# Prefetching the indirect gathers of the next edge tile in both attention passes

A Trainium2 kernel in raw Bass, reviewed for correctness before it was run.

## The reference

~~~python
import numpy as np
import jax
import jax.numpy as jnp
def _softmax(x, axis=-1):
    return jax.nn.softmax(x, axis=axis)
def _gelu(x):
    return jax.nn.gelu(x, approximate=True)
def _silu(x):
    return jax.nn.silu(x)
def _sigmoid(x):
    return jax.nn.sigmoid(x)
def _layernorm(x, axis=-1, eps=1e-05):
    m = jnp.mean(x, axis=axis, keepdims=True)
    v = jnp.var(x, axis=axis, keepdims=True)
    return (x - m) / jnp.sqrt(v + eps)
def _scatter_add(tgt, idx, src, axis=0):
    return tgt.at[idx].add(src)
def _segment_sum(src, seg, n):
    return jax.ops.segment_sum(src, seg, n)
kernel_name = 'mk_gnn_resnorm_d1_gnn_r8_258065'
def setup_inputs(seed: int=0):
    np.random.seed(seed)
    _w = jnp.asarray
    def _rec_inputs():
        import jax
        import jax.numpy as jnp
        _gk = jax.random.key(seed)
        x = -0.0003713 + 1 * jax.random.normal(jax.random.fold_in(_gk, 1), (6250, 256), jnp.float32)
        src = jax.random.randint(jax.random.fold_in(_gk, 2), (100000,), 0, 6250, jnp.int32)
        dst = jax.random.randint(jax.random.fold_in(_gk, 3), (100000,), 0, 6250, jnp.int32)
        _o = jnp.argsort(dst, stable=True)
        src = src[_o]
        dst = dst[_o]
        edge_type_5 = jax.random.randint(jax.random.fold_in(_gk, 12), (100000,), 0, 5, jnp.int32)
        return (x, src, dst, edge_type_5)
    x, src, dst, edge_type_5 = _rec_inputs()
    def _L0_gnn_setup():
        import jax, jax.numpy as jnp
        import numpy as np
        N = 6250
        E = 100000
        IN = 256
        HEADS = 4
        OUT = 64
        R = 5
        HD = HEADS * OUT
        key = jax.random.key(seed)
        ks = jax.random.split(key, 10)
        x = jax.random.normal(ks[0], (N, IN), jnp.float32)
        src = jax.random.randint(ks[1], (E,), 0, N, jnp.int32)
        dst = jax.random.randint(ks[2], (E,), 0, N, jnp.int32)
        edge_index = jnp.stack([src, dst])
        edge_type = jax.random.randint(ks[3], (E,), 0, R, jnp.int32)
        wlim = float(np.sqrt(6.0 / (IN + HD)))
        blim = float(1.0 / np.sqrt(IN))
        Wq = jax.random.uniform(ks[4], (R, IN, HD), jnp.float32, -wlim, wlim)
        Wk = jax.random.uniform(ks[5], (R, IN, HD), jnp.float32, -wlim, wlim)
        Wv = jax.random.uniform(ks[6], (R, IN, HD), jnp.float32, -wlim, wlim)
        bq = jax.random.uniform(ks[7], (R, HD), jnp.float32, -blim, blim)
        bk = jax.random.uniform(ks[8], (R, HD), jnp.float32, -blim, blim)
        bv = jax.random.uniform(ks[9], (R, HD), jnp.float32, -blim, blim)
        bias = jnp.zeros((HD,), jnp.float32)
        return {'x': x, 'edge_index': edge_index, 'edge_type': edge_type, 'Wq': Wq, 'bq': bq, 'Wk': Wk, 'bk': bk, 'Wv': Wv, 'bv': bv, 'bias': bias}
    _L0_gnn_all = _L0_gnn_setup()
    _L0_gnn_in = {k: v for k, v in _L0_gnn_all.items() if k in ('Wq', 'bq', 'Wk', 'bk', 'Wv', 'bv', 'bias')}
    del _L0_gnn_all
    return {'x': x, 'src': src, 'dst': dst, 'edge_type_5': edge_type_5, 'L0_gnn_Wq': _L0_gnn_in['Wq'], 'L0_gnn_bq': _L0_gnn_in['bq'], 'L0_gnn_Wk': _L0_gnn_in['Wk'], 'L0_gnn_bk': _L0_gnn_in['bk'], 'L0_gnn_Wv': _L0_gnn_in['Wv'], 'L0_gnn_bv': _L0_gnn_in['bv'], 'L0_gnn_bias': _L0_gnn_in['bias']}
def reference(x, src, dst, edge_type_5, L0_gnn_Wq, L0_gnn_bq, L0_gnn_Wk, L0_gnn_bk, L0_gnn_Wv, L0_gnn_bv, L0_gnn_bias):
    import jax
    import jax.numpy as jnp
    def _L0_gnn_ref(x, edge_index, edge_type, Wq, bq, Wk, bk, Wv, bv, bias):
        import jax, jax.numpy as jnp
        import numpy as np
        N = 6250
        E = 100000
        IN = 256
        HEADS = 4
        OUT = 64
        R = 5
        HD = HEADS * OUT
        scale = OUT ** (-0.5)
        Q = (jnp.einsum('nc,rch->rnh', x, Wq) + bq[:, None, :]).reshape(R, N, HEADS, OUT)
        K = (jnp.einsum('nc,rch->rnh', x, Wk) + bk[:, None, :]).reshape(R, N, HEADS, OUT)
        V = (jnp.einsum('nc,rch->rnh', x, Wv) + bv[:, None, :]).reshape(R, N, HEADS, OUT)
        src, dst = (edge_index[0], edge_index[1])
        q_i = Q[edge_type, dst]
        k_j = K[edge_type, src]
        v_j = V[edge_type, src]
        score = jnp.sum(q_i * k_j, axis=-1) * scale
        seg = dst * R + edge_type
        m = jax.ops.segment_max(score, seg, num_segments=N * R)
        e = jnp.exp(score - m[seg])
        s = jax.ops.segment_sum(e, seg, num_segments=N * R)
        alpha = e / s[seg]
        out = jax.ops.segment_sum(v_j * alpha[..., None], dst, num_segments=N)
        return out.reshape(N, HD) + bias
    edge_index = jnp.stack([src, dst])
    x = _layernorm(x + _L0_gnn_ref(x, edge_index, edge_type_5, L0_gnn_Wq, L0_gnn_bq, L0_gnn_Wk, L0_gnn_bk, L0_gnn_Wv, L0_gnn_bv, L0_gnn_bias), axis=-1)
    return x
_drawn_inputs = setup_inputs
def setup_inputs(seed=0):
    import zlib
    import numpy as np
    out = dict(_drawn_inputs(seed))
    spreads = {'L0_gnn_bias': (0.0, 0.1)}
    factors = {'L0_gnn_bq': 3.653, 'L0_gnn_bk': 8.0}
    for name, (base, spread) in spreads.items():
        noise = np.random.default_rng([zlib.crc32(name.encode()), seed]).standard_normal(out[name].shape)
        drawn = base * np.exp(spread * noise) if base else spread * noise
        out[name] = jnp.asarray(drawn.astype(out[name].dtype))
    for name, factor in factors.items():
        out[name] = (out[name] * factor).astype(out[name].dtype)
    return out
~~~

## The kernel before

This version passed the check below.

~~~python
from contextlib import ExitStack
import concourse.bass as bass
from concourse import mybir
P = 128
def gnn_kernel(nc, x, src, dst, etype, Wq, bq, Wk, bk, Wv, bv, bias, out):
    f32, i32 = mybir.dt.float32, mybir.dt.int32
    ALU, ACT, AX = mybir.AluOpType, mybir.ActivationFunctionType, mybir.AxisListType
    N, C = x.shape
    R = Wq.shape[0]
    H, D = 4, C // 4
    E = src.shape[0]
    T = -(-E // P)
    FULL = E // T
    REST = E - FULL * T
    KC = C // P
    SEG = N * R
    TRASH = SEG + 1
    ROWS = -(-(TRASH + P) // (6 * P)) * 6 * P
    FILLS = 6
    W = C + H
    NT = -(-N // P)
    LASTN = N - (NT - 1) * P
    UNITS = 3 * R
    CH = 2 * C
    NCH = -(-UNITS // 2)
    NB = 4
    BIG = 3.0e38
    EPS = 1e-5
    SCALE = float(D) ** -0.5
    k_tab = nc.dram_tensor("k_tab", (SEG, C), f32).ap()
    v_tab = nc.dram_tensor("v_tab", (SEG, C), f32).ap()
    q_tab = nc.dram_tensor("q_tab", (SEG, C), f32).ap()
    max_tab = nc.dram_tensor("max_tab", (ROWS, H), f32).ap()
    sum_tab = nc.dram_tensor("sum_tab", (ROWS, W), f32).ap()
    sum_rows = sum_tab[0:SEG, :].rearrange("(n r) w -> n (r w)", r=R)
    tabs = [t.rearrange("(n r) c -> n (r c)", r=R) for t in (k_tab, v_tab, q_tab)]
    ctx = ExitStack()
    with ctx:
        def sb(name, shape, dt=f32):
            return ctx.enter_context(nc.sbuf_tensor(name, shape, dt))
        def pb(name, shape, dt=f32):
            return ctx.enter_context(nc.psum_tensor(name, shape, dt))
        def sem(name):
            return ctx.enter_context(nc.semaphore(name))
        w_sb = sb("w_sb", [P, KC, UNITS, C])
        b_sb = sb("b_sb", [P, UNITS, C])
        bias_sb = sb("bias_sb", [P, C])
        x_sb = sb("x_sb", [P, 2, C])
        xT_sb = sb("xT_sb", [P, KC, P])
        stage = sb("stage", [P, 2, UNITS * C])
        ident = sb("ident", [P, P])
        before = sb("before", [P, P])
        trash = sb("trash", [P, 1])
        part_i = sb("part_i", [P, 1], i32)
        low = sb("low", [P, ROWS // P * H])
        zero = sb("zero", [P, ROWS // P // FILLS * W])
        src_i = sb("src_i", [P, T], i32)
        dst_i = sb("dst_i", [P, T], i32)
        typ_i = sb("typ_i", [P, T], i32)
        typ_f = sb("typ_f", [P, T])
        tmp_f = sb("tmp_f", [P, T])
        seg_f = sb("seg_f", [P, T])
        ix_all = sb("ix_all", [P, T, 3], i32)
        scat_all = sb("scat_all", [P, T], i32)
        scores = sb("scores", [P, T, H])
        ix = sb("ix", [P, 4], i32)
        key = sb("key", [P, 1])
        kt = sb("kt", [P, C])
        qt = sb("qt", [P, C])
        prod = sb("prod", [P, C])
        eq = sb("eq", [P, P])
        pen = sb("pen", [P, P])
        junk = sb("junk", [P, P])
        dup = sb("dup", [P, 1])
        first = sb("first", [P, 1])
        scat_f = sb("scat_f", [P, 1])
        sc = sb("sc", [P, H])
        masked = sb("masked", [P, H, P])
        m_old = sb("m_old", [P, H])
        m_tile = sb("m_tile", [P, H])
        m_new = sb("m_new", [P, H])
        diff = sb("diff", [P, H])
        pay = sb("pay", [P, W])
        tot = sb("tot", [P, W])
        fin_in = sb("fin_in", [P, R, W])
        fin_x = sb("fin_x", [P, C])
        rden = sb("rden", [P, R, H])
        wnum = sb("wnum", [P, R, C])
        y = sb("y", [P, C])
        stats = sb("stats", [P, 6])
        mv = sb("mv", [P, 2])
        std = sb("std", [P, 1])
        eps_t = sb("eps_t", [P, 1])
        rstd = sb("rstd", [P, 1])
        o_sb = sb("o_sb", [P, C])
        xT_ps = pb("xT_ps", [P, KC * P])
        banks = [pb(f"proj_ps{i}", [P, CH]) for i in range(NB)]
        key_ps = pb("key_ps", [P, P])
        srow_ps = pb("srow_ps", [P, H, P])
        tot_ps = pb("tot_ps", [P, W])
        s_const = sem("s_const")
        s_pool = sem("s_pool")
        s_init = sem("s_init")
        s_w = sem("s_w")
        s_edges = sem("s_edges")
        s_x = [sem("s_x0"), sem("s_x1")]
        s_xT = sem("s_xT")
        s_xTc = sem("s_xTc")
        s_proj = sem("s_proj")
        s_bank = sem("s_bank")
        s_tab = [sem("s_tab0"), sem("s_tab1")]
        s_dve = sem("s_dve")
        s_ix = sem("s_ix")
        s_kt, s_qt, s_mt = sem("s_kt"), sem("s_qt"), sem("s_mt")
        s_key = sem("s_key")
        s_krow = sem("s_krow")
        s_sc = sem("s_sc")
        s_srow = sem("s_srow")
        s_mnew = sem("s_mnew")
        s_mout = sem("s_mout")
        s_chA = sem("s_chA")
        s_ixB = sem("s_ixB")
        s_vB, s_mB = sem("s_vB"), sem("s_mB")
        s_diff = sem("s_diff")
        s_exp = sem("s_exp")
        s_pay = sem("s_pay")
        s_tot = sem("s_tot")
        s_totc = sem("s_totc")
        s_add = sem("s_add")
        s_chB = sem("s_chB")
        s_fin, s_finx, s_var, s_std, s_o, s_out, s_chF = (sem("s_fin"), sem("s_finx"), sem("s_var"), sem("s_std"), sem("s_o"),
                                                  sem("s_out"), sem("s_chF"))
        class Chain:
            def __init__(self, eng, sem, base=0):
                self.eng, self.sem, self.base, self.n = eng, sem, base, 0
            def __call__(self, ins, apart=False):
                self.n += 1
                ins.then_inc(self.sem, 1)
                self.eng.wait_ge(self.sem, self.base + self.n)
                if apart:
                    self.eng.nop(nofuse=True)
        def signal(eng, ins, sem, value):
            ins.then_inc(sem, 1)
            eng.wait_ge(sem, value)
        def wait_apart(eng, sem, value):
            eng.wait_ge(sem, value)
            eng.nop(nofuse=True)
        block = ctx.enter_context(nc.Block())
        LA, LB, LF = 13, 2, 8
        @block.gpsimd
        def _(pool):
            c = Chain(pool, s_pool)
            c(nc.gpsimd.memset(ident[:], 0.0))
            c(nc.gpsimd.affine_select(out=ident[:], in_=ident[:], compare_op=ALU.not_equal, fill=1.0,
                                      base=0, pattern=[[-1, P]], channel_multiplier=1))
            c(nc.gpsimd.memset(before[:], 1.0))
            c(nc.gpsimd.affine_select(out=before[:], in_=before[:], compare_op=ALU.is_gt, fill=0.0,
                                      base=0, pattern=[[-1, P]], channel_multiplier=1))
            c(nc.gpsimd.iota(part_i[:], [[1, 1]], base=TRASH, channel_multiplier=1))
            nc.gpsimd.memset(eps_t[:], EPS).then_inc(s_const, 1)
            pool.wait_ge(s_init, 5)
            pool.dma_start(max_tab.rearrange("(p g) h -> p (g h)", p=P), low[:]).then_inc(s_mout, 16)
            for f in range(FILLS):
                pool.dma_start(sum_tab.rearrange("(p f g) w -> p f (g w)", p=P, f=FILLS)[:, f, :],
                               zero[:]).then_inc(s_add, 16)
            pool.wait_ge(s_tab[0], 48 * (NT // 2 + 1))
            pool.wait_ge(s_tab[1], 48 * (NT // 2))
            with pool.Fori(0, T) as t:
                wait_apart(pool, s_ix, t + 1)
                pool.indirect_dma_start(kt[:], None, k_tab,
                                        bass.IndirectOffsetOnAxis(ap=ix[:, 0:1], axis=0)).then_inc(s_kt, 16)
                pool.indirect_dma_start(qt[:], None, q_tab,
                                        bass.IndirectOffsetOnAxis(ap=ix[:, 1:2], axis=0)).then_inc(s_qt, 16)
                wait_apart(pool, s_mout, 16 * (t + 1))
                pool.indirect_dma_start(m_old[:], None, max_tab,
                                        bass.IndirectOffsetOnAxis(ap=ix[:, 2:3], axis=0)).then_inc(s_mt, 16)
                wait_apart(pool, s_mnew, t + 1)
                pool.indirect_dma_start(max_tab, bass.IndirectOffsetOnAxis(ap=ix[:, 3:4], axis=0),
                                        m_new[:], None).then_inc(s_mout, 16)
            with pool.Fori(0, T) as t:
                wait_apart(pool, s_ixB, t + 1)
                pool.indirect_dma_start(kt[:], None, v_tab,
                                        bass.IndirectOffsetOnAxis(ap=ix[:, 0:1], axis=0)).then_inc(s_vB, 16)
                pool.wait_ge(s_mout, 16 * (T + 1))
                pool.indirect_dma_start(m_old[:], None, max_tab,
                                        bass.IndirectOffsetOnAxis(ap=ix[:, 2:3], axis=0)).then_inc(s_mB, 16)
                wait_apart(pool, s_totc, t + 1)
                wait_apart(pool, s_add, 16 * (t + FILLS))
                pool.indirect_dma_start(sum_tab, bass.IndirectOffsetOnAxis(ap=ix[:, 3:4], axis=0),
                                        tot[:], None, compute_op=ALU.add).then_inc(s_add, 16)
        @block.sync
        def _(sp):
            for j, w in enumerate((Wk, Wv, Wq)):
                for k in range(KC):
                    sp.dma_start(w_sb[:, k, j * R:(j + 1) * R, :],
                                 w[:, k * P:(k + 1) * P, :].rearrange("r p c -> p r c")).then_inc(s_w, 16)
            for j, b in enumerate((bk, bv, bq)):
                sp.dma_start(b_sb[:, j * R:(j + 1) * R, :].rearrange("p r c -> p (r c)"),
                             b.rearrange("(o r) c -> o (r c)", o=1).broadcast_to([P, R * C])).then_inc(s_w, 16)
            sp.dma_start(bias_sb[:], bias.rearrange("(o c) -> o c", o=1).broadcast_to([P, C])).then_inc(s_w, 16)
            sp.wait_ge(s_init, 3)
            for a, v in ((src_i, src), (dst_i, dst), (typ_i, etype)):
                sp.dma_start(a[0:FULL, :], v[0:FULL * T].rearrange("(p t) -> p t", t=T)).then_inc(s_edges, 16)
                sp.dma_start(a[FULL:FULL + 1, 0:REST],
                             v[FULL * T:E].rearrange("(p t) -> p t", p=1)).then_inc(s_edges, 16)
            def load(t, n, slot, wait):
                if wait is not None:
                    sp.wait_ge(s_xT, wait)
                sp.dma_start(x_sb[0:n, slot, :], x[bass.ds(t * P, n), :]).then_inc(s_x[slot], 16)
            def store(t, n, slot):
                sp.wait_ge(s_bank, NB + NCH * (t + 1))
                for j in range(3):
                    sp.dma_start(tabs[j][bass.ds(t * P, n), :],
                                 stage[0:n, slot, j * R * C:(j + 1) * R * C]).then_inc(s_tab[slot], 16)
            load(0, P, 0, None)
            load(1, P, 1, None)
            with sp.Fori(0, NT // 2 - 1) as i:
                for u in range(2):
                    store(2 * i + u, P, u)
                    load(2 * i + u + 2, P, u, 2 * i + u + 1)
            store(NT - 3, P, 0)
            load(NT - 1, LASTN, 0, NT - 2)
            store(NT - 2, P, 1)
            store(NT - 1, LASTN, 0)
            sp.wait_ge(s_add, 16 * (T + FILLS))
            def finish(t, n):
                sp.wait_ge(s_o, t + 1)
                sp.dma_start(fin_in[0:n, :, :].rearrange("p r w -> p (r w)"),
                             sum_rows[bass.ds(t * P, n), :]).then_inc(s_fin, 16)
                sp.dma_start(fin_x[0:n, :], x[bass.ds(t * P, n), :]).then_inc(s_finx, 16)
                sp.wait_ge(s_o, t + 2)
                sp.dma_start(out[bass.ds(t * P, n), :], o_sb[0:n, :]).then_inc(s_out, 16)
                wait_apart(sp, s_out, 16 * (t + 1))
            with sp.Fori(0, NT - 1) as t:
                finish(t, P)
            finish(NT - 1, LASTN)
        @block.tensor
        def _(pe):
            pe.wait_ge(s_const, 1)
            pe.wait_ge(s_w, 16 * (3 * KC + 4))
            def project(t, n, slot, loads):
                pe.wait_ge(s_x[slot], loads)
                pe.wait_ge(s_xTc, t + 1)
                for k in range(KC):
                    last = nc.tensor.transpose(xT_ps[:, k * P:k * P + n], x_sb[0:n, slot, k * P:(k + 1) * P],
                                               ident[0:n, 0:n])
                last.then_inc(s_xT, 1)
                pe.wait_ge(s_xTc, t + 2)
                for c in range(NCH):
                    w = min(CH, UNITS * C - c * CH)
                    pe.wait_ge(s_bank, NCH * t + c + 1)
                    for k in range(KC):
                        last = nc.tensor.matmul(banks[c % NB][0:n, 0:w], xT_sb[:, k, 0:n],
                                                w_sb[:, k, :, :].rearrange("p u c -> p (u c)")[:, c * CH:c * CH + w],
                                                start=(k == 0), stop=(k == KC - 1))
                    last.then_inc(s_proj, 1)
            with pe.Fori(0, NT // 2) as i:
                for u in range(2):
                    project(2 * i + u, P, u, 16 * (i + 1))
            project(NT - 1, LASTN, 0, 16 * (NT // 2 + 1))
            with pe.Fori(0, T) as t:
                pe.wait_ge(s_key, t + 1)
                nc.tensor.transpose(key_ps[:], key[:, 0:1].broadcast_to([P, P]), ident[:]).then_inc(s_krow, 1)
                pe.wait_ge(s_sc, t + 1)
                for h in range(H):
                    last = nc.tensor.transpose(srow_ps[:, h, :], sc[:, h:h + 1].broadcast_to([P, P]), ident[:])
                last.then_inc(s_srow, 1)
            with pe.Fori(0, T) as t:
                pe.wait_ge(s_key, T + t + 1)
                nc.tensor.transpose(key_ps[:], key[:, 0:1].broadcast_to([P, P]), ident[:]).then_inc(s_krow, 1)
                pe.wait_ge(s_pay, t + 1)
                nc.tensor.matmul(tot_ps[:], eq[:], pay[:], start=True, stop=True).then_inc(s_tot, 1)
        @block.scalar
        def _(act):
            act.wait_ge(s_init, 5)
            def copy_xT(t, n):
                act.wait_ge(s_xT, t + 1)
                act.wait_ge(s_proj, NCH * t + NCH)
                nc.scalar.copy(xT_sb[:, :, 0:n], xT_ps[:, :].rearrange("p (k n) -> p k n", n=P)[:, :, 0:n]
                               ).then_inc(s_xTc, 1)
            with act.Fori(0, NT - 1) as t:
                copy_xT(t, P)
            copy_xT(NT - 1, LASTN)
            with act.Fori(0, T) as t:
                act.wait_ge(s_diff, t + 1)
                nc.scalar.activation(pay[:, C:W], diff[:], ACT.Exp).then_inc(s_exp, 1)
            with act.Fori(0, NT) as t:
                act.wait_ge(s_var, t + 1)
                nc.scalar.activation(std[:], mv[:, 1:2], ACT.Sqrt, bias=eps_t[:]).then_inc(s_std, 1)
        @block.vector
        def _(dve):
            nc.vector.memset(src_i[:], 0).then_inc(s_init, 1)
            nc.vector.memset(dst_i[:], N).then_inc(s_init, 1)
            nc.vector.memset(typ_i[:], 0).then_inc(s_init, 1)
            nc.vector.memset(low[:], -BIG).then_inc(s_init, 1)
            nc.vector.memset(zero[:], 0.0).then_inc(s_init, 1)
            nc.vector.memset(stage[:, 0, 0:1], 0.0).then_inc(s_bank, NB)
            nc.vector.memset(xT_sb[:, 0, 0:1], 0.0).then_inc(s_xTc, 1)
            nc.vector.memset(stage[:, 0, 1:2], 0.0).then_inc(s_proj, NCH)
            nc.vector.memset(mv[:], 0.0).then_inc(s_o, 1)
            nc.vector.memset(fin_in[:], 0.0)
            dve.wait_ge(s_const, 1)
            dve.wait_ge(s_w, 16 * (3 * KC + 4))
            def stage_tile(t, n, slot, stored):
                if stored is not None:
                    dve.wait_ge(s_tab[slot], stored)
                for c in range(NCH):
                    w = min(CH, UNITS * C - c * CH)
                    dve.wait_ge(s_proj, NCH * t + NCH + c + 1)
                    last = nc.vector.tensor_tensor(stage[0:n, slot, c * CH:c * CH + w], banks[c % NB][0:n, 0:w],
                                                   b_sb[0:n, :, :].rearrange("p u c -> p (u c)")[:, c * CH:c * CH + w],
                                                   ALU.add)
                    last.then_inc(s_bank, 1)
            stage_tile(0, P, 0, None)
            stage_tile(1, P, 1, None)
            with dve.Fori(1, NT // 2) as i:
                for u in range(2):
                    stage_tile(2 * i + u, P, u, 48 * i)
            stage_tile(NT - 1, LASTN, 0, 48 * (NT // 2))
            dve.wait_ge(s_edges, 16 * 6)
            c = Chain(dve, s_dve)
            c(nc.vector.tensor_copy(typ_f[:], typ_i[:]))
            c(nc.vector.tensor_copy(tmp_f[:], src_i[:]))
            c(nc.vector.scalar_tensor_tensor(out=tmp_f[:], in0=tmp_f[:], scalar=float(R), in1=typ_f[:],
                                             op0=ALU.mult, op1=ALU.add))
            c(nc.vector.tensor_copy(ix_all[:, :, 0], tmp_f[:]))
            c(nc.vector.tensor_copy(tmp_f[:], dst_i[:]))
            c(nc.vector.scalar_tensor_tensor(out=seg_f[:], in0=tmp_f[:], scalar=float(R), in1=typ_f[:],
                                             op0=ALU.mult, op1=ALU.add))
            c(nc.vector.tensor_scalar(tmp_f[:], seg_f[:], float(SEG - 1), None, ALU.min))
            c(nc.vector.tensor_copy(ix_all[:, :, 1], tmp_f[:]))
            c(nc.vector.tensor_copy(ix_all[:, :, 2], seg_f[:]))
            c(nc.vector.tensor_copy(trash[:], part_i[:]))
            def equal(c, t, turn):
                signal(dve, nc.vector.tensor_copy(key[:], seg_f[:, bass.ds(t, 1)]), s_key, turn + t + 1)
                dve.wait_ge(s_krow, turn + t + 1)
                c(nc.vector.tensor_scalar(eq[:], key_ps[:], key[:, 0:1], None, ALU.is_equal))
            with dve.Fori(0, T) as t:
                c = Chain(dve, s_chA, t * LA)
                signal(dve, nc.vector.tensor_copy(ix[:, 0:3], ix_all[:, bass.ds(t, 1), :].rearrange("p o c -> p (o c)")), s_ix, t + 1)
                equal(c, t, 0)
                c(nc.vector.tensor_tensor(junk[:], eq[:], before[:], ALU.mult))
                c(nc.vector.tensor_reduce(dup[:], junk[:], AX.X, ALU.max))
                c(nc.vector.tensor_tensor(first[:], trash[:], key[:], ALU.subtract))
                c(nc.vector.scalar_tensor_tensor(out=scat_f[:], in0=first[:], scalar=dup[:, 0:1], in1=key[:],
                                                 op0=ALU.mult, op1=ALU.add))
                c(nc.vector.tensor_copy(ix[:, 3:4], scat_f[:]))
                c(nc.vector.tensor_copy(scat_all[:, bass.ds(t, 1)], scat_f[:]))
                dve.wait_ge(s_kt, 16 * (t + 1))
                dve.wait_ge(s_qt, 16 * (t + 1))
                c(nc.vector.tensor_tensor(prod[:], kt[:], qt[:], ALU.mult))
                c(nc.vector.tensor_reduce(sc[:], prod[:].rearrange("p (h d) -> p h d", h=H), AX.X, ALU.add))
                c(nc.vector.tensor_scalar(sc[:], sc[:], SCALE, None, ALU.mult))
                signal(dve, nc.vector.tensor_copy(scores[:, bass.ds(t, 1), :].rearrange("p o h -> p (o h)"), sc[:]), s_sc, t + 1)
                c(nc.vector.tensor_scalar(pen[:], eq[:], 1.0, BIG, ALU.subtract, ALU.mult))
                dve.wait_ge(s_srow, t + 1)
                c(nc.vector.tensor_tensor(masked[:], srow_ps[:], pen[:, None, :].broadcast_to([P, H, P]), ALU.add))
                c(nc.vector.tensor_reduce(m_tile[:], masked[:], AX.X, ALU.max))
                dve.wait_ge(s_mt, 16 * (t + 1))
                signal(dve, nc.vector.tensor_tensor(m_new[:], m_tile[:], m_old[:], ALU.max), s_mnew, t + 1)
                dve.wait_ge(s_mout, 16 * (t + 2))
                assert c.n == LA, c.n
            with dve.Fori(0, T) as t:
                c = Chain(dve, s_chB, t * LB)
                c(nc.vector.tensor_copy(ix[:, 0:3], ix_all[:, bass.ds(t, 1), :].rearrange("p o c -> p (o c)")))
                signal(dve, nc.vector.tensor_copy(ix[:, 3:4], scat_all[:, bass.ds(t, 1)]), s_ixB, t + 1)
                equal(c, t, T)
                dve.wait_ge(s_mB, 16 * (t + 1))
                signal(dve, nc.vector.tensor_tensor(diff[:], scores[:, bass.ds(t, 1), :].rearrange("p o h -> p (o h)"),
                                          m_old[:], ALU.subtract), s_diff, t + 1)
                dve.wait_ge(s_exp, t + 1)
                dve.wait_ge(s_vB, 16 * (t + 1))
                signal(dve, nc.vector.tensor_tensor(pay[:, 0:C].rearrange("p (h d) -> p h d", h=H),
                                          kt[:].rearrange("p (h d) -> p h d", h=H),
                                          pay[:, C:W].unsqueeze(2).broadcast_to([P, H, D]), ALU.mult), s_pay, t + 1)
                dve.wait_ge(s_tot, t + 1)
                signal(dve, nc.vector.tensor_copy(tot[:], tot_ps[:]), s_totc, t + 1)
                dve.wait_ge(s_add, 16 * (t + FILLS + 1))
                assert c.n == LB, c.n
            def finish(t, n):
                c = Chain(dve, s_chF, t * LF)
                dve.wait_ge(s_fin, 16 * (t + 1))
                dve.wait_ge(s_finx, 16 * (t + 1))
                c(nc.vector.tensor_scalar(rden[0:n], fin_in[0:n, :, C:W], 1e-30, None, ALU.max))
                c(nc.vector.reciprocal(rden[0:n], rden[0:n]))
                for r in range(R):
                    last = nc.vector.tensor_tensor(wnum[0:n, r, :].rearrange("p (h d) -> p h d", h=H),
                                                   fin_in[0:n, r, 0:C].rearrange("p (h d) -> p h d", h=H),
                                                   rden[0:n, r, :].unsqueeze(2).broadcast_to([n, H, D]), ALU.mult)
                c(last)
                c(nc.vector.tensor_reduce(y[0:n, :], wnum[0:n].rearrange("p r c -> p c r"), AX.X, ALU.add))
                c(nc.vector.tensor_tensor(y[0:n, :], y[0:n, :], bias_sb[0:n, :], ALU.add))
                c(nc.vector.tensor_tensor(y[0:n, :], y[0:n, :], fin_x[0:n, :], ALU.add))
                c(nc.vector.bn_stats(stats[0:n, :], y[0:n, :]), apart=True)
                signal(dve, nc.vector.bn_aggr(mv[0:n, :], stats[0:n, :]), s_var, t + 1)
                dve.wait_ge(s_std, t + 1)
                c(nc.vector.reciprocal(rstd[0:n], std[0:n]))
                signal(dve, nc.vector.tensor_scalar(o_sb[0:n, :], y[0:n, :], mv[0:n, 0:1], rstd[0:n, 0:1],
                                          ALU.subtract, ALU.mult), s_o, t + 2)
                assert c.n == LF, c.n
            with dve.Fori(0, NT - 1) as t:
                finish(t, P)
            finish(NT - 1, LASTN)
_INS = ["x", "src", "dst", "edge_type_5", "L0_gnn_Wq", "L0_gnn_bq", "L0_gnn_Wk", "L0_gnn_bk", "L0_gnn_Wv",
        "L0_gnn_bv", "L0_gnn_bias"]
def kernel(**inputs):
    import numpy as np
    import concourse.bacc as bacc
    from concourse.bass_utils import run_bass_kernel_spmd as run
    nc = bacc.Bacc("TRN2", target_bir_lowering=False, num_devices=1)
    arrays = {f"in_{n}": np.ascontiguousarray(inputs[n]) for n in _INS}
    args = [nc.dram_tensor(n, a.shape, mybir.dt.from_np(a.dtype), kind="ExternalInput").ap()
            for n, a in arrays.items()]
    out = nc.dram_tensor("out_0", inputs["x"].shape, mybir.dt.float32, kind="ExternalOutput").ap()
    gnn_kernel(nc, *args, out)
    return run(nc, [arrays], core_ids=[0]).results[0]["out_0"]
~~~

## The change

The change issues the K/Q row gathers of the next edge tile (first pass) and the V/max row gathers of the next tile (second pass) before the current trip has fully retired. They then overlap the scatter into `max_tab` or `sum_tab` and the start of the next trip. Each gather set gets a prologue issue, index columns are refreshed one tile ahead, and a zeroed extra column in `ix_all` feeds the harmless gather after the last tile. The waits for the scatters move from the end of a trip to just before the index column and payload they protect are rewritten.

~~~diff
--- before.py
+++ after.py
@@ -59,9 +59,9 @@
         typ_i = sb("typ_i", [P, T], i32)
         typ_f = sb("typ_f", [P, T])
         tmp_f = sb("tmp_f", [P, T])
         seg_f = sb("seg_f", [P, T])
-        ix_all = sb("ix_all", [P, T, 3], i32)
+        ix_all = sb("ix_all", [P, T + 1, 3], i32)
         scat_all = sb("scat_all", [P, T], i32)
         scores = sb("scores", [P, T, H])
         ix = sb("ix", [P, 4], i32)
         key = sb("key", [P, 1])
@@ -110,8 +110,9 @@
         s_bank = sem("s_bank")
         s_tab = [sem("s_tab0"), sem("s_tab1")]
         s_dve = sem("s_dve")
         s_ix = sem("s_ix")
+        s_ixm = sem("s_ixm")
         s_kt, s_qt, s_mt = sem("s_kt"), sem("s_qt"), sem("s_mt")
         s_key = sem("s_key")
         s_krow = sem("s_krow")
         s_sc = sem("s_sc")
@@ -164,31 +165,42 @@
                 pool.dma_start(sum_tab.rearrange("(p f g) w -> p f (g w)", p=P, f=FILLS)[:, f, :],
                                zero[:]).then_inc(s_add, 16)
             pool.wait_ge(s_tab[0], 48 * (NT // 2 + 1))
             pool.wait_ge(s_tab[1], 48 * (NT // 2))
-            with pool.Fori(0, T) as t:
-                wait_apart(pool, s_ix, t + 1)
+            def gather_kq():
                 pool.indirect_dma_start(kt[:], None, k_tab,
                                         bass.IndirectOffsetOnAxis(ap=ix[:, 0:1], axis=0)).then_inc(s_kt, 16)
                 pool.indirect_dma_start(qt[:], None, q_tab,
                                         bass.IndirectOffsetOnAxis(ap=ix[:, 1:2], axis=0)).then_inc(s_qt, 16)
+            pool.wait_ge(s_ix, 1)
+            gather_kq()
+            with pool.Fori(0, T) as t:
                 wait_apart(pool, s_mout, 16 * (t + 1))
+                wait_apart(pool, s_ixm, t + 1)
                 pool.indirect_dma_start(m_old[:], None, max_tab,
                                         bass.IndirectOffsetOnAxis(ap=ix[:, 2:3], axis=0)).then_inc(s_mt, 16)
                 wait_apart(pool, s_mnew, t + 1)
                 pool.indirect_dma_start(max_tab, bass.IndirectOffsetOnAxis(ap=ix[:, 3:4], axis=0),
                                         m_new[:], None).then_inc(s_mout, 16)
-            with pool.Fori(0, T) as t:
-                wait_apart(pool, s_ixB, t + 1)
+                wait_apart(pool, s_ix, t + 2)
+                gather_kq()
+            def gather_vm():
                 pool.indirect_dma_start(kt[:], None, v_tab,
                                         bass.IndirectOffsetOnAxis(ap=ix[:, 0:1], axis=0)).then_inc(s_vB, 16)
-                pool.wait_ge(s_mout, 16 * (T + 1))
                 pool.indirect_dma_start(m_old[:], None, max_tab,
                                         bass.IndirectOffsetOnAxis(ap=ix[:, 2:3], axis=0)).then_inc(s_mB, 16)
+            pool.wait_ge(s_mout, 16 * (T + 1))
+            pool.wait_ge(s_ixB, 1)
+            gather_vm()
+            with pool.Fori(0, T) as t:
                 wait_apart(pool, s_totc, t + 1)
                 wait_apart(pool, s_add, 16 * (t + FILLS))
                 pool.indirect_dma_start(sum_tab, bass.IndirectOffsetOnAxis(ap=ix[:, 3:4], axis=0),
                                         tot[:], None, compute_op=ALU.add).then_inc(s_add, 16)
+                wait_apart(pool, s_ixB, t + 2)
+                gather_vm()
+            pool.wait_ge(s_vB, 16 * (T + 1))
+            pool.wait_ge(s_mB, 16 * (T + 1))
         @block.sync
         def _(sp):
             for j, w in enumerate((Wk, Wv, Wq)):
                 for k in range(KC):
@@ -298,8 +310,9 @@
             nc.vector.memset(xT_sb[:, 0, 0:1], 0.0).then_inc(s_xTc, 1)
             nc.vector.memset(stage[:, 0, 1:2], 0.0).then_inc(s_proj, NCH)
             nc.vector.memset(mv[:], 0.0).then_inc(s_o, 1)
             nc.vector.memset(fin_in[:], 0.0)
+            nc.vector.memset(ix_all[:, T, :], 0)
             dve.wait_ge(s_const, 1)
             dve.wait_ge(s_w, 16 * (3 * KC + 4))
             def stage_tile(t, n, slot, stored):
                 if stored is not None:
@@ -322,34 +335,38 @@
             c(nc.vector.tensor_copy(typ_f[:], typ_i[:]))
             c(nc.vector.tensor_copy(tmp_f[:], src_i[:]))
             c(nc.vector.scalar_tensor_tensor(out=tmp_f[:], in0=tmp_f[:], scalar=float(R), in1=typ_f[:],
                                              op0=ALU.mult, op1=ALU.add))
-            c(nc.vector.tensor_copy(ix_all[:, :, 0], tmp_f[:]))
+            c(nc.vector.tensor_copy(ix_all[:, 0:T, 0], tmp_f[:]))
             c(nc.vector.tensor_copy(tmp_f[:], dst_i[:]))
             c(nc.vector.scalar_tensor_tensor(out=seg_f[:], in0=tmp_f[:], scalar=float(R), in1=typ_f[:],
                                              op0=ALU.mult, op1=ALU.add))
             c(nc.vector.tensor_scalar(tmp_f[:], seg_f[:], float(SEG - 1), None, ALU.min))
-            c(nc.vector.tensor_copy(ix_all[:, :, 1], tmp_f[:]))
-            c(nc.vector.tensor_copy(ix_all[:, :, 2], seg_f[:]))
+            c(nc.vector.tensor_copy(ix_all[:, 0:T, 1], tmp_f[:]))
+            c(nc.vector.tensor_copy(ix_all[:, 0:T, 2], seg_f[:]))
             c(nc.vector.tensor_copy(trash[:], part_i[:]))
             def equal(c, t, turn):
                 signal(dve, nc.vector.tensor_copy(key[:], seg_f[:, bass.ds(t, 1)]), s_key, turn + t + 1)
                 dve.wait_ge(s_krow, turn + t + 1)
                 c(nc.vector.tensor_scalar(eq[:], key_ps[:], key[:, 0:1], None, ALU.is_equal))
+            signal(dve, nc.vector.tensor_copy(ix[:, 0:2], ix_all[:, 0, 0:2]), s_ix, 1)
             with dve.Fori(0, T) as t:
                 c = Chain(dve, s_chA, t * LA)
-                signal(dve, nc.vector.tensor_copy(ix[:, 0:3], ix_all[:, bass.ds(t, 1), :].rearrange("p o c -> p (o c)")), s_ix, t + 1)
+                signal(dve, nc.vector.tensor_copy(ix[:, 2:3], ix_all[:, bass.ds(t, 1), 2]), s_ixm, t + 1)
                 equal(c, t, 0)
                 c(nc.vector.tensor_tensor(junk[:], eq[:], before[:], ALU.mult))
                 c(nc.vector.tensor_reduce(dup[:], junk[:], AX.X, ALU.max))
                 c(nc.vector.tensor_tensor(first[:], trash[:], key[:], ALU.subtract))
                 c(nc.vector.scalar_tensor_tensor(out=scat_f[:], in0=first[:], scalar=dup[:, 0:1], in1=key[:],
                                                  op0=ALU.mult, op1=ALU.add))
+                dve.wait_ge(s_mout, 16 * (t + 1))
                 c(nc.vector.tensor_copy(ix[:, 3:4], scat_f[:]))
                 c(nc.vector.tensor_copy(scat_all[:, bass.ds(t, 1)], scat_f[:]))
                 dve.wait_ge(s_kt, 16 * (t + 1))
                 dve.wait_ge(s_qt, 16 * (t + 1))
                 c(nc.vector.tensor_tensor(prod[:], kt[:], qt[:], ALU.mult))
+                signal(dve, nc.vector.tensor_copy(ix[:, 0:2], ix_all[:, bass.ds(t + 1, 1), 0:2].rearrange(
+                    "p o c -> p (o c)")), s_ix, t + 2)
                 c(nc.vector.tensor_reduce(sc[:], prod[:].rearrange("p (h d) -> p h d", h=H), AX.X, ALU.add))
                 c(nc.vector.tensor_scalar(sc[:], sc[:], SCALE, None, ALU.mult))
                 signal(dve, nc.vector.tensor_copy(scores[:, bass.ds(t, 1), :].rearrange("p o h -> p (o h)"), sc[:]), s_sc, t + 1)
                 c(nc.vector.tensor_scalar(pen[:], eq[:], 1.0, BIG, ALU.subtract, ALU.mult))
@@ -357,14 +374,15 @@
                 c(nc.vector.tensor_tensor(masked[:], srow_ps[:], pen[:, None, :].broadcast_to([P, H, P]), ALU.add))
                 c(nc.vector.tensor_reduce(m_tile[:], masked[:], AX.X, ALU.max))
                 dve.wait_ge(s_mt, 16 * (t + 1))
                 signal(dve, nc.vector.tensor_tensor(m_new[:], m_tile[:], m_old[:], ALU.max), s_mnew, t + 1)
-                dve.wait_ge(s_mout, 16 * (t + 2))
                 assert c.n == LA, c.n
+            dve.wait_ge(s_mout, 16 * (T + 1))
+            dve.wait_ge(s_kt, 16 * (T + 1))
+            dve.wait_ge(s_qt, 16 * (T + 1))
+            signal(dve, nc.vector.tensor_copy(ix[:, 0:3], ix_all[:, 0, :]), s_ixB, 1)
             with dve.Fori(0, T) as t:
                 c = Chain(dve, s_chB, t * LB)
-                c(nc.vector.tensor_copy(ix[:, 0:3], ix_all[:, bass.ds(t, 1), :].rearrange("p o c -> p (o c)")))
-                signal(dve, nc.vector.tensor_copy(ix[:, 3:4], scat_all[:, bass.ds(t, 1)]), s_ixB, t + 1)
                 equal(c, t, T)
                 dve.wait_ge(s_mB, 16 * (t + 1))
                 signal(dve, nc.vector.tensor_tensor(diff[:], scores[:, bass.ds(t, 1), :].rearrange("p o h -> p (o h)"),
                                           m_old[:], ALU.subtract), s_diff, t + 1)
@@ -373,10 +391,13 @@
                 signal(dve, nc.vector.tensor_tensor(pay[:, 0:C].rearrange("p (h d) -> p h d", h=H),
                                           kt[:].rearrange("p (h d) -> p h d", h=H),
                                           pay[:, C:W].unsqueeze(2).broadcast_to([P, H, D]), ALU.mult), s_pay, t + 1)
                 dve.wait_ge(s_tot, t + 1)
+                dve.wait_ge(s_add, 16 * (t + FILLS))
+                c(nc.vector.tensor_copy(ix[:, 3:4], scat_all[:, bass.ds(t, 1)]))
                 signal(dve, nc.vector.tensor_copy(tot[:], tot_ps[:]), s_totc, t + 1)
-                dve.wait_ge(s_add, 16 * (t + FILLS + 1))
+                signal(dve, nc.vector.tensor_copy(ix[:, 0:3], ix_all[:, bass.ds(t + 1, 1), :].rearrange(
+                    "p o c -> p (o c)")), s_ixB, t + 2)
                 assert c.n == LB, c.n
             def finish(t, n):
                 c = Chain(dve, s_chF, t * LF)
                 dve.wait_ge(s_fin, 16 * (t + 1))
~~~

## The check

The check is the build for the chip, then a run in the instruction-level simulator with its race detector on. The run must end, and the outputs must be finite and agree with the reference within bounds. The ways it can end:

A. it passes
B. a data race: two accesses to the same memory (SBUF, PSUM or DRAM) that nothing orders, a PSUM bank conflict among them
C. a semaphore race: a wait that different increments can meet, or an increment or clear that is not ordered with a wait and can change what the wait sees
D. deadlock or hang: instructions wait on each other for ever, whether the build finds the cycle, the simulator stops, or the run times out
E. NaN or inf turns up in an output or on the way
F. wrong values: finite, but they differ from the reference by more than the check allows
G. a read of memory that was never written or still holds another tile's data, or an access out of bounds
H. the build refuses the kernel: no space, an operand or instruction that the hardware rules do not allow, or a check of the builder such as low-precision accumulation
I. the chip stops the program with an error

## The review, before the run

**First pass, `ix`.**
- Columns 0:2 are rewritten for t+1 only after `s_kt` and `s_qt` reach 16*(t+1) and after the chained `prod`. Gather t has therefore finished with both its indices and its destination.
- Column 2 is rewritten at the top of a trip. The previous trip waited `s_mt` at 16*t, so the gather that read it is done.
- Column 3 is now guarded by `dve.wait_ge(s_mout, 16 * (t + 1))`. The fill gives 16 and scatter t-1 brings the total to 16*(t+1), so the scatter that read the column has landed. The same wait covers `m_new`.
- Writing one column while a DMA reads another is not new. The old kernel wrote column 3 while gathers on columns 0 and 1 were in flight.

**First pass, `kt`, `qt`, `m_old`.**
- Gather t+1 waits `s_ix` at t+2, signalled after `prod` completed. Only `prod` is read afterwards.
- `m_old` is refilled after Pool passed `s_mnew` of the previous trip.
- `max_tab` is read after scatter t-1, by `wait_apart(pool, s_mout, 16 * (t + 1))`.

**Handover.** The extra gather brings `s_kt` and `s_qt` to 16 + 16*T. DVE waits exactly 16*(T+1) on each, and on `s_mout`, before it signals `s_ixB` to 1. Pool's V gather into `kt` is thus ordered behind the surplus K gather through DVE.

**Second pass.**
- `s_add` stands at 16*(t+FILLS) once scatter t-1 is done. DVE waits for that before rewriting `ix[:, 3:4]` and `tot`.
- The scatter waits `s_totc`, which follows the chained index copy.
- `ix[:, 0:3]` is rewritten after both `s_mB` and `s_vB` were waited in the same trip. `kt` and `m_old` have also been consumed by `pay` and `diff`, both waited.
- Scatter t may still be in flight, but in SBUF it reads only column 3 and `tot`.
- `eq` and `pay` remain protected by `s_tot`.
- Pool's final waits of 16*(T+1) on `s_vB` and `s_mB` match one prologue plus T issues.

**Counts.** `LA` is 13: one in `equal`, six through `scat_all`, then `prod`, two for `sc`, `pen`, `masked`, `m_tile`. `LB` is 2: `equal` and the column 3 copy. `s_ix` and `s_ixB` end at T+1, and Pool's last waits are t+2 = T+1. `s_ixm` ends at T.

**Deadlock.** In trip t DVE needs K/Q gathers issued in the prologue or at the end of Pool's trip t-1. Pool then needs `s_ixm`, `s_mnew` and `s_ix`, none of which DVE holds back on later Pool work. The second pass has the same shape. No semaphore gains its next increment before its consumer has passed the earlier wait.

**Surplus column.** T = 782, so `ix_all` has 783 entries and t+1 reaches 782 at most. `memset(ix_all[:, T, :], 0)` has no semaphore of its own. Many later DVE instructions are waited on before it is read, and the passing version already left the `fin_in` memset in that state. Row 0 exists in every table, and the surplus rows are never consumed.

**Space, PSUM, numerics.** SBUF totals about 195 KB per partition, under the roughly 208 KiB the Trainium skill's SBUF page gives as usable. PSUM use and the PE program are untouched. Arithmetic and accumulation order are the same.

**Wait forms.** The new non-`apart` Pool waits before indirect DMAs hold constants, as the old `pool.wait_ge(s_mout, 16 * (T + 1))` did. Waits on loop values before indirect DMAs keep `wait_apart`.

**Least trusted place.** `ix_all[:, bass.ds(t + 1, 1), 0:2].rearrange("p o c -> p (o c)")` merges a length-1 dimension of step 3 with a run of 2. The old form merged a full row of 3, which is contiguous. A strict merge rule that ignores length 1 would refuse this at build. The merge is well defined because `o` has one element, so it most likely builds.

Chances: A 83, B 4, C 2, D 2, E 1, F 1, G 1, H 5, I 1.

Forecast: A

## The result

The version passed the check.

## Which parts matter

Each of these was run through the same check:

- the change without its part at lines 180 to 302 (from `with pool.Fori(0, T) as t:`) of the kernel before: deadlocked ("DeadlockException: Deadlock detected! / simulate(): machine quiescent with 14 timeline(s) still parked — deadlock: /   core 0 I-230: parked on SemWait { wait: SyncWait { sync_type: semaphore, id: 134, ant_name: Some("s_add"), wait_mode: sem_ge_imm, wait_value: Some(12608), wait_reg: None }, receive_overhead_ns: 0 }")
- the change without its part at lines 352 to 378 (from `c(nc.vector.tensor_reduce(sc[:], prod[:].rearrange("p (h d) -> p h d",`) of the kernel before: deadlocked ("DeadlockException: Deadlock detected! / simulate(): machine quiescent with 14 timeline(s) still parked — deadlock: /   core 0 I-106: parked on SemWait { wait: SyncWait { sync_type: semaphore, id: 114, ant_name: Some("s_ix"), wait_mode: sem_ge_reg, wait_value: None, wait_reg: Some("Pool_tmp_103") }, receive_overhead_ns: 8 }")

## Why

The change holds because every buffer that a prefetch reuses has its last reader or writer waited on before the next issue.

**K/Q prefetch, `ix[:, 0:2]`, `kt`, `qt`.** DVE waits `dve.wait_ge(s_kt, 16 * (t + 1))` and the same on `s_qt`. It then runs the chained `prod`, refreshes columns 0:2 and raises `s_ix` to t+2. Pool issues the next pair only after `wait_apart(pool, s_ix, t + 2)`. Only one K gather and one Q gather are therefore in flight at a time.

Two runs bear on this hand-off.

- **Without lines 180 to 302.** By line count this removes the tail `gather_kq()` of Pool's first loop, the Pool edits of the second pass and the surplus-column memset.
  - The printed waiter needs `s_add` at 12608 = 16 * (782 + 6). That is SP's `sp.wait_ge(s_add, 16 * (T + FILLS))`, placed before the finish. The increments it still lacks after the six fills come from Pool's second loop, after Pool's first.
  - Counted from the code, the prologue leaves `s_kt` at 16. In trip 1 DVE stops at `s_kt` 32, ahead of its `m_new`. Pool's trip 1 stands at `wait_apart(pool, s_mnew, t + 1)`, needing 2. No remaining Pool instruction before that point issues the missing gather, so Pool waits for DVE, and DVE for a gather that nobody issues.
- **Without lines 352 to 378.** By line count this removes DVE's refresh of `ix[:, 0:2]`, the hand-over and the DVE edits of the second pass, and puts back the `s_mout` wait at the end of a trip, which trip 0's scatter meets.
  - The printed waiter is on `s_ix` with a register value. The only such wait left in that variant is `wait_apart(pool, s_ix, t + 2)`, after the scatter and before `gather_kq()`.
  - `s_ix` stays at 1, so Pool stops there in trip 0. DVE goes on to trip 1 and stops at `s_kt` 32, which needs the gather behind Pool's wait.

Prefetch and refresh are thus a pair, and neither works alone.

**`ix[:, 3:4]` and `m_new`.** The scatter of trip t-1 reads both. `dve.wait_ge(s_mout, 16 * (t + 1))` covers the fill plus t scatters, and precedes both rewrites. Dropping it would leave the rewrite of column 3 unordered with the scatter (not run); `m_new` would still be ordered through `s_mt`, since Pool issues that gather after its own `s_mout` wait.

**`max_tab`.** Pool waits `s_mout` at 16*(t+1) before each `m_old` gather, and at 16*(T+1) before the second pass reads the table.

**Hand-over.** The surplus gather brings `s_kt` and `s_qt` to 16*(T+1). DVE waits for both before it rewrites `ix[:, 0:3]` and raises `s_ixB` to 1, so the V gather cannot meet the surplus K gather in `kt`. Waiting only for 16*T would leave that pair unordered (not run).

**Second pass.** `dve.wait_ge(s_add, 16 * (t + FILLS))` retires scatter t-1 before column 3 and `tot` change. `ix[:, 0:3]` is refreshed after `s_mB`, `s_vB`, `diff` and `pay`. Scatter t may still be running, but in SBUF it reads only column 3 and `tot`.

**Surplus column.** `ix_all[:, T, :]` is zero, a valid row of every table, and what it fetches is never used.

**Not settled.** Both runs remove several edits together and stop in the first pass. Neither tests the second-pass edits, the memset, the moved `s_mout` wait or Pool's closing waits alone. No timing is shown, so how much overlap is gained is unknown.

## On a chip

On a chip the order rests on the code waiting for the full 16 of each DMA before each reuse, which the Trainium skill's page on DMA bandwidth and descriptors gives as the only sign that all data has landed. The page adds that a multiple of 16 can be reached early when two DMAs in flight share a semaphore; in the two passes each gather or scatter semaphore has one DMA in flight at a time, and the six fills on `s_add` are awaited by their total. The `ix_all[:, T, :]` memset has no semaphore of its own and relies on the many waited DVE instructions before its read; no chip run is shown. Nothing shown says whether the prefetch saves time there.

## The review in hindsight

The forecast was right. The deciding step was to follow each `ix` column separately: columns 0:2 behind `s_kt`, `s_qt` and `prod`, column 2 behind `s_mt`, column 3 behind `s_mout` or `s_add`. The totals followed, with the surplus gather bringing `s_kt` to 16 + 16*T. The deadlock paragraph says that DVE needs gathers "issued in the prologue or at the end of Pool's trip t-1". The two runs with a part left out both break that link, one from each side, along with the other edits they remove.

The doubt about `rearrange("p o c -> p (o c)")` on a two-of-three column slice was fair to raise, and the build accepted it.

One sentence is too wide: "No semaphore gains its next increment before its consumer has passed the earlier wait." The six fill DMAs all raise `s_add` with no wait between them. That is safe because the first consumer waits for the full 16*FILLS, but it is a different argument from the one given.

## What to carry to other kernels

When a loop is changed to issue the next trip's load early, check the issue and its permission as a pair: the producer's prologue and tail, and the consumer's refresh signal of t+2. Removing either side here, together with other edits, deadlocked the kernel. Then follow each index column and buffer to the last DMA or engine instruction that reads or writes it, and count the surplus load after the last trip in every later wait. A deadlock report may name a waiter far downstream, as the `s_add` wait did, so count back to the first increment that is missing.
